# A change to a kernel

A Trainium2 kernel in raw Bass. Each change is traced through the code before it is run; then its result is given, and at the end why.

## The inputs

From the reference program:

~~~python
kernel_name = 'mk_cond_resid_d2_seqx_r2_b4e9fa'
~~~

The reference program's inputs, by name, type and shape:

~~~text
x: float32 [8, 512, 512]
cond_256: float32 [8, 128]
mask_SxS_bk1: bool [512, 512]
L0_cond_Wq: float32 [512, 512]
L0_cond_Wk: float32 [512, 512]
L0_cond_Wv: float32 [512, 512]
L0_cond_Wo: float32 [512, 512]
L0_cond_rms_scale: float32 [512]
L0_cond_Wc: float32 [1024, 128]
L0_cond_bc: float32 [1024]
L1_cond_q_right: float32 [4, 128]
L1_cond_spectral_gate: float32 [1, 1, 1, 128]
~~~

## The kernel

This version passes the check below. Parts that the changes do not touch are left out, as marked.

~~~python
from contextlib import ExitStack
import concourse.bass as bass
from concourse import mybir
ALU = mybir.AluOpType
ACT = mybir.ActivationFunctionType
AX_X = mybir.AxisListType.X
F32 = mybir.dt.float32
F32R = mybir.dt.float32r
BF16 = mybir.dt.bfloat16
U8 = mybir.dt.uint8
P = 128
B, S, E = 8, 512, 512
H, D = 16, 32
C = 128
KC = E // P
TC = S // P
HG = P // D
# ... lines 18 to 29 stand in the diff
def f32(ap):
# ... lines 31 to 54 stand in the diff
        def sem(name):
            return ctx.enter_context(nc.semaphore(name))
        x_raw = [raw[:, 0], raw[:, 1]]
        w_raw = [raw[:, 2], raw[:, 3]]
# ... lines 59 to 61 left out
        x_lo = sb("x_lo", [P, 2, KC, S], F32R)
        qk_hi = [late[:, j, :].bitcast(F32R) for j in range(4)]
        qk_lo = [late[:, 4 + j, :].bitcast(F32R) for j in range(4)]
        v_out = sb("v_out", [P, 4, E], F32)
# ... lines 66 to 73 stand in the diff
        nan_part = sb("nan_part", [P, 1], F32)
# ... lines 75 to 82 left out
        mod = sb("mod", [B, 2 * E], F32)
        quat = sb("quat", [P, 12, C], F32)
        square = sb("square", [P, 12, C], F32)
# ... lines 86 to 88 left out
        left = w_raw[0].rearrange("p k (i d) -> p k i d", i=4)
        right = w_raw[1].rearrange("p k (j d) -> p k j d", j=4)
        mod_ps = ctx.enter_context(nc.psum_tensor("mod_ps", [P, 3, 512], F32))
        loaded = sem("loaded")
# ... lines 93 to 107 left out
        v_stored = [sem(f"v_stored{i}") for i in range(4)]
# ... lines 109 to 115 stand in the diff
            def load_x(b, p):
                sp.dma_start(x_raw[p], xT[b].rearrange("(k p) t -> p k t", p=P)).then_inc(x_in[p], 16)
            def load_w(n):
                sp.dma_start(w_raw[n % 2], wT[W_ORDER[n]].rearrange("(k p) e -> p k e", p=P)).then_inc(w_in[n % 2], 16)
            for k in range(KC):
                sp.dma_start(w_raw[0][:, k], wT[W_ORDER[0]][k * P:(k + 1) * P, :]).then_inc(first_in[k], 16)
                sp.dma_start(x_raw[0][:, k], xT[0, k * P:(k + 1) * P, :]).then_inc(first_in[k], 16)
            load_w(1)
# ... lines 124 to 130 stand in the diff
            sp.dma_start(gate_b[:, :], gate.partition_broadcast(P)).then_inc(loaded, 16)
            sp.dma_start(wc[:, :], wcT).then_inc(loaded, 16)
            sp.dma_start(bc8[:, :], bc.partition_broadcast(B)).then_inc(loaded, 16)
            sp.dma_start(rms8[:, :], rms_scale.partition_broadcast(B)).then_inc(loaded, 16)
# ... lines 135 to 140 left out
            def store_qk(b, which, g):
                sp.wait_ge(qk_lo_ready, QKT * b + NG * which + g + 1)
                to = scr["qk"[which]][b * NG + g]
# ... lines 144 to 174 left out
        def _(act):
# ... lines 176 to 183 left out
            def batch(b, p, more, first=False):
# ... lines 185 to 192 left out
                for m in range(QKT):
# ... lines 194 to 196 left out
                    act.activation(qk_hi[m % 4], proj[:, m % 4, :], ACT.Copy,
                                   scale=QSCALE if m < NG else 1.0).then_inc(qk_hi_ready, 1)
# ... lines 199 to 212 left out
        def _(dve):
# ... lines 214 to 234 left out
            done = [0]
            def link(ins):
                done[0] += 1
                ins.then_inc(dve_step, 1)
# ... lines 239 to 245 stand in the diff
            link(dve.tensor_scalar(row_nan[:, :], row_nan[:, :], 0.0, None, ALU.mult))
            dve.tensor_reduce(nan_part[:, :], row_nan[:, :], AX_X, ALU.add).then_inc(nan_ready, 1)
            dve.wait_ge(sig_exp, 1)
            link(dve.tensor_scalar(c_sig[:, :], c_sig[:, :], 1.0, None, ALU.add))
# ... lines 250 to 263 left out
        def _(pe):
            def passes(out, hi, lo, other_hi, other_lo, first=False):
                for k in range(KC):
# ... lines 267 to 270 left out
                    last = pe.matmul(out, lo(k), other_hi(k), start=False, stop=(k == KC - 1))
                last.then_inc(projected, 1)
            def batch(b, p, first=False):
                for c in range(VT):
# ... lines 275 to 279 left out
                    passes(proj[:, c, :], lambda k: x_hi[:, p, k, t], lambda k: x_lo[:, p, k, t],
                           lambda k: w_hi[2][:, k, :], lambda k: w_lo[2][:, k, :],
                           first=first and c == 0)
# ... lines 283 to 305 left out
        def _(pool):
            done = [0]
            def link(ins):
                done[0] += 1
                ins.then_inc(pool_step, 1)
                pool.wait_ge(pool_step, done[0])
# ... lines 312 to 343 left out
            for k in range(4):
                for j in range(4):
                    q, sign = by_right[k][j]
                    last = pool.tensor_scalar(right[:, k, j, :], quat[:, 8 + q, :], float(sign), 0.0, ALU.mult, ALU.add)
            link(last)
            for k in range(4):
                to = rot if k == 0 else term
                for j in range(4):
                    last = pool.tensor_tensor(to[:, j], left[:, k], right[:, k, j, :].unsqueeze(1).to_broadcast([P, 4, C]),
                                              ALU.mult)
                link(last)
                if k > 0:
                    link(pool.tensor_tensor(rot[:, :, :, :], rot[:, :, :, :], term[:, :, :, :], ALU.add))
# ... lines 357 to 363 stand in the diff
        def ps(name, shape):
# ... lines 365 to 380 stand in the diff
        o_lo = sb("o_lo", [P, 2, NG, S], F32R)
        mod = sb("mod_b", [P, 2, 2 * E])
        x_s = late[:, 4:6, :]
        scaled = sb("scaled", [P, E])
        junk = sb("junk", [P, E], BF16)
# ... lines 386 to 390 left out
        tail_inv_rms = sb("tail_inv_rms", [P, TC])
# ... lines 392 to 414 stand in the diff
        scaled_ready = sem("scaled_ready")
# ... lines 416 to 437 stand in the diff
        tail_mean, tail_rstd = sem("tail_mean"), sem("tail_rstd")
        tail_shifted, tail_summed = sem("tail_shifted"), sem("tail_summed")
# ... lines 440 to 464 stand in the diff
                sp.dma_start(mod[:, b % 2], mod_scr[b].partition_broadcast(P)).then_inc(mod_in[b % 2], 16)
            def load_x(b, c):
                if TC * b + c >= 2:
                    sp.wait_ge(rotated, TC * b + c - 1)
                sp.dma_start(x_s[:, c % 2], x[b, c * P:(c + 1) * P, :]).then_inc(x_in[c % 2], 16)
# ... lines 470 to 502 stand in the diff
            for j in range(2):
                sp.wait_ge(stored[j], 16 * CHUNKS // 2)
            for c in range(TC):
# ... lines 506 to 644 stand in the diff
                    dve.wait_ge(mod_in[b % 2], 16 * (b // 2 + 1))
                dve.wait_ge(squared, m + 1)
                if m > 0:
                    dve.wait_ge(summed, m)
                dve.tensor_tensor(scaled[:, :], y_ps[:, :], mod[:, b % 2, E:], ALU.mult).then_inc(scaled_ready, 1)
            def residual(m):
                c = m % TC
                dve.wait_ge(scaled_ready, m + 1)
                dve.wait_ge(rstd_ready, m + 1)
# ... lines 654 to 694 stand in the diff
                dve.wait_ge(tail_mixed, i + 1)
                dve.tensor_tensor(tail_mix[:, 0:2, :], tail_mix[:, 0:2, :], tail_mix[:, 2:4, :],
                                  ALU.add).then_inc(tail_paired, 1)
                dve.wait_ge(tail_paired, i + 1)
# ... lines 699 to 718 stand in the diff
            for c in (2, 3):
# ... lines 720 to 738 stand in the diff
                if m > 0:
                    act.wait_ge(squared, m)
                if m >= 2:
# ... lines 742 to 765 stand in the diff
            def split(u):
# ... lines 767 to 773 stand in the diff
                                   ALU.subtract).then_inc(o_ready, 1)
            def shift(m):
                b, c = m // TC, m % TC
                if c == 0:
                    pool.wait_ge(mod_in[b % 2], 16 * (b // 2 + 1))
                pool.wait_ge(x_in[c % 2], 16 * (m // 2 + 1))
                pool.tensor_tensor(x_s[:, c % 2], x_s[:, c % 2], mod[:, b % 2, 0:E], ALU.add).then_inc(shifted, 1)
# ... lines 781 to 786 stand in the diff
                if m >= 2:
                    pool.wait_ge(summed, m - 1)
                pool.tensor_tensor(rstd[:, c % 2:c % 2 + 1], mean_sq[:, c % 2:c % 2 + 1], neg_half[:, :],
                                   ALU.pow).then_inc(rstd_ready, 1)
            def rotate(m):
                c = m % TC
                pool.wait_ge(summed, m + 1)
                if m >= 2:
                    pool.wait_ge(stored[c % 2], 16 * (m // 2))
                if m >= 1:
                    pool.wait_ge(rotated, m)
                rotation_products(pool, mix, x_s[:, c % 2]).then_inc(mixing, 1)
                pool.wait_ge(mixing, m + 1)
                pool.tensor_tensor(mix[:, 0:2, :], mix[:, 0:2, :], mix[:, 2:4, :], ALU.add).then_inc(paired, 1)
                pool.wait_ge(paired, m + 1)
# ... lines 802 to 810 stand in the diff
                if u > 0:
                    split(u - 1)
                if u > NG:
                    rotate(u - NG - 1)
                if u >= NG:
# ... lines 816 to 822 stand in the diff
                    pool.tensor_tensor(tail_x[c], tail_x[c], mod[:, 1, 0:E], ALU.add).then_inc(tail_shifted, 1)
                cols = slice(2 * pair, 2 * pair + 2)
                pool.wait_ge(tail_squared, 2 * pair + 2)
                pool.tensor_scalar(tail_mean_sq[:, cols], tail_sum_sq[:, cols], 1.0 / E, RMS_EPS,
                                   ALU.mult, ALU.add).then_inc(tail_mean, 1)
                pool.wait_ge(tail_mean, pair + 1)
# ... lines 829 to 842 stand in the diff
    with ExitStack() as ctx:
# ... lines 844 to 850 stand in the diff
            pass
# ... lines 852 to 860 stand in the diff
    from concourse.bass_utils import run_bass_kernel_spmd
    def laid(a):
        return np.ascontiguousarray(a)
    nc = bacc.Bacc("TRN2", target_bir_lowering=False, num_devices=1)
    x, cond = np.asarray(inputs["x"]), np.asarray(inputs["cond_256"])
    arrays = {
        "x": laid(x),
        "xT": laid(x.transpose(0, 2, 1)),
# ... lines 869 to 875 stand in the diff
        "woT": laid(np.asarray(inputs["L0_cond_Wo"]).T),
        "rms_scale": laid(inputs["L0_cond_rms_scale"]),
        "wcT": laid(np.asarray(inputs["L0_cond_Wc"]).T),
        "bc": laid(inputs["L0_cond_bc"]),
        "q_right": laid(np.asarray(inputs["L1_cond_q_right"]).reshape(-1)),
        "gate": laid(np.asarray(inputs["L1_cond_spectral_gate"]).reshape(-1)),
    }
# ... lines 883 to 889 stand in the diff
    return r.results[0]["out_0"]
~~~

## The check

Each version is built for the chip and then run in the instruction-level simulator with its race detector on. The run must end, and the outputs must be finite and agree with the reference within bounds. A version can fail by a data race, a semaphore race, a deadlock, NaN or inf, wrong values, a read of memory that it has not written, or a refusal by the build. The simulator fills memory that was never written with NaN and refuses most reads of bytes that still belong to an earlier tile. The race detector takes semaphore waits and drains, with what follows from them, as order. Queue order serves between TensorE's matmuls and transposes, except in the row-tile case below; on another engine it does not order a compute instruction's write after an earlier compute instruction's read, whatever the distance. It also counts as data races, when nothing orders them, two engines on one PSUM bank and 32-partition quadrant, reads included; two matmuls from different row tiles of one tiling mode into one bank and quadrant; and two Pool instructions in which different Q7 cores both read or both write the same 16 partitions, the cores being counted from each operand's start partition. A wait on an engine's compute instruction covers its earlier compute instructions. Most reads of SBUF or PSUM bytes last written under another tensor's name are refused, padding included.

## Change 1, to the kernel above

~~~diff
--- before.py
+++ after.py
@@ -18,12 +18,12 @@
 NG = H // HG
 U = B * NG
 TILES = TC * HG
-RB = 3
-RING, BANKS = 12, 3
-AHEAD, TURN_AFTER = 23, 18
-VALUE_AT, PROJECT_AT, SQUARE_AT = 3, 8, 15
-RESCALE_AT, SUMS_AT, VALUES_AT, RESIDUAL_AT = 5, 6, 7, 12
-PAIR_AT, TOTAL_AT = (1, 9), (12, 4)
+N = U * TILES
+RING, SLOTS = 12, HG + 1
+SCORE_AHEAD, MASK_AHEAD, EXP_AHEAD = 10, 6, 4
+VALUE_AT, SCALE_AT, PROJECT_AT = 2, 2, 3
+NORM_AT, INVERT_AT, RESCALE_AT, RESIDUAL_AT, SQUARE_AT = 4, 0, 1, 2, 0
+BURST, SKIPS = 4, (4, 9, 14)
 MASKED = 1e30
 QSCALE = -float(D) ** -0.5
 RMS_EPS, NORM_EPS = 1e-6, 1e-8
@@ -31,24 +31,21 @@
     return ap.bitcast(F32)
 class Rows:
     def __init__(self, nc, ctx, scr):
-        self.q = [ctx.enter_context(nc.sbuf_tensor(f"q_rows{i}", [P, HG, S], F32R)) for i in range(2)]
-        self.k = [ctx.enter_context(nc.sbuf_tensor(f"k_rows{i}", [P, HG, S], F32R)) for i in range(2)]
-        self.q_in = [ctx.enter_context(nc.semaphore(f"q_in{i}")) for i in range(RB)]
-        self.k_in = [ctx.enter_context(nc.semaphore(f"k_in{i}")) for i in range(RB)]
+        self.q = ctx.enter_context(nc.sbuf_tensor("q_rows", [P, 2, HG, S], F32R))
+        self.k = ctx.enter_context(nc.sbuf_tensor("k_rows", [P, 2, HG, S], F32R))
+        self.q_in = [ctx.enter_context(nc.semaphore(f"q_in{i}")) for i in range(2)]
+        self.k_in = [ctx.enter_context(nc.semaphore(f"k_in{i}")) for i in range(2)]
         self.scr = scr
-    def add_third(self, nc, ctx):
-        self.q.append(ctx.enter_context(nc.sbuf_tensor("q_rows2", [P, HG, S], F32R)))
-        self.k.append(ctx.enter_context(nc.sbuf_tensor("k_rows2", [P, HG, S], F32R)))
     def load(self, sp, u):
-        p = u % RB
-        for r in range(3):
+        p = u % 2
+        for r in range(4):
             rows = slice(r * D, (r + 1) * D)
-            sp.dma_start(f32(self.q[p][rows]),
+            sp.dma_start(f32(self.q[rows, p]),
                          self.scr["q"][u, r % 2].rearrange("(i d) t -> d i t", d=D)).then_inc(self.q_in[p], 16)
-            sp.dma_start(f32(self.k[p][rows]),
+            sp.dma_start(f32(self.k[rows, p]),
                          self.scr["k"][u, r // 2].rearrange("(i d) t -> d i t", d=D)).then_inc(self.k_in[p], 16)
-def projections(nc, xT, wT, scr, raw, rows, late, qk_stored, wo_hi, wo_lo, mask, maskT, condT, cond, wcT, bc, rms_scale,
-                q_right, gate, mod_scr, mask_bias, maskT_bias, rot, ident):
+def projections(nc, xT, wT, scr, raw, rows, late, qk_stored, wo_hi, wo_lo, mask, condT, cond, wcT, bc, rms_scale,
+                q_right, gate, mod_scr, mask_bias, rot, ident):
     with ExitStack() as ctx:
         def sb(name, shape, dt):
             return ctx.enter_context(nc.sbuf_tensor(name, shape, dt))
@@ -66,8 +63,6 @@
         proj = ctx.enter_context(nc.psum_tensor("proj", [P, 4, 512], F32))
         mask_words = sb("mask_words", [P, TC, S // 4], mybir.dt.int32)
         mask_u8 = mask_words[:, :, :].bitcast(U8)
-        maskT_words = sb("maskT_words", [P, TC, S // 4], mybir.dt.int32)
-        maskT_u8 = maskT_words[:, :, :].bitcast(U8)
         row_least = sb("row_least", [P, TC], F32)
         row_open = sb("row_open", [P, TC], F32)
         row_nan = sb("row_nan", [P, TC], F32)
@@ -109,7 +104,7 @@
         VT, QKT = TC, 2 * NG
         TASKS = VT + QKT
         W_ORDER = (2, 0, 1, 3)
-        LOADED = 16 * 9
+        LOADED = 16 * 8
         block = ctx.enter_context(nc.Block())
         @block.sync
         def _(sp):
@@ -124,7 +119,6 @@
             sp.wait_ge(first_lo, 2 * KC)
             load_w(2)
             sp.dma_start(mask_words[:, :, :], mask.rearrange("(c p) t -> p c t", p=P)).then_inc(loaded, 16)
-            sp.dma_start(maskT_words[:, :, :], maskT.rearrange("(c p) t -> p c t", p=P)).then_inc(loaded, 16)
             sp.dma_start(cT[:, :], condT).then_inc(loaded, 16)
             sp.dma_start(quat[:, 0:8, :], cond.partition_broadcast(P)).then_inc(loaded, 16)
             sp.dma_start(quat[:, 8:12, :], q_right.partition_broadcast(P)).then_inc(loaded, 16)
@@ -239,7 +233,6 @@
                 dve.wait_ge(dve_step, done[0])
             dve.wait_ge(loaded, LOADED)
             link(dve.tensor_scalar(mask_bias[:, :, :], mask_u8, MASKED, None, ALU.mult))
-            link(dve.tensor_scalar(maskT_bias[:, :, :], maskT_u8, MASKED, None, ALU.mult))
             link(dve.tensor_reduce(row_least[:, :], mask_bias[:, :, :], AX_X, ALU.min))
             link(dve.tensor_scalar(row_open[:, :], row_least[:, :], MASKED / 2, None, ALU.is_lt))
             link(dve.reciprocal(row_nan[:, :], row_open[:, :]))
@@ -357,7 +350,7 @@
             for i in range(4):
                 last = pool.tensor_scalar(rot[:, i, i, :], rot[:, i, i, :], 1.0, 1.0, ALU.mult, ALU.add)
             last.then_inc(rot_ready, 1)
-def attention(nc, x, scr, rows, late, qk_stored, mod_scr, out, mask_bias, maskT_bias, rot, ident, wo_hi, wo_lo):
+def attention(nc, x, scr, rows, late, qk_stored, mod_scr, out, mask_bias, rot, ident, wo_hi, wo_lo):
     with ExitStack() as ctx:
         def sb(name, shape, dt=F32):
             return ctx.enter_context(nc.sbuf_tensor(name, shape, dt))
@@ -365,16 +358,12 @@
             return ctx.enter_context(nc.psum_tensor(name, shape, F32))
         def sem(name):
             return ctx.enter_context(nc.semaphore(name))
-        rows.add_third(nc, ctx)
         v_sb = sb("v_sb", [P, 2, TC, E])
-        weights = sb("weights", [P, RING, S])
-        least = sb("least", [P, 2, TC, HG])
-        least_parts = sb("least_parts", [P, TC, P])
-        least_rows = sb("least_rows", [2 * HG, S])
-        pair_sum = sb("pair_sum", [P, HG, S])
-        ones = sb("ones", [P, D])
-        sums_T = sb("sums_T", [P, S // D, D])
-        inv = sb("inv", [P, S // D])
+        probs = sb("probs", [P, RING, S])
+        turned_probs = sb("turned_probs", [P, SLOTS, TC, S])
+        den = sb("den", [P, 2, HG, TC])
+        least = sb("least", [P, 2, TILES])
+        inv = sb("inv", [P, HG, TC])
         inv_T = sb("inv_T", [P, S])
         o_T = sb("o_T", [P, 2, S])
         o_hi = sb("o_hi", [P, 2, NG, S], F32R)
@@ -392,23 +381,19 @@
         neg_half = sb("minus_half", [P, 1])
         mix = late[:, 0:4, :]
         acc = late[:, 6:8, :]
-        row_ps = ps("row_ps", [P, 2, 512])
-        score_ps = ps("score_ps", [P, BANKS, 512])
+        score_ps = ps("score_ps", [P, 4, 512])
+        turn_ps = ps("turn_ps", [P, 2, 512])
         value_ps = ps("value_ps", [P, 512])
-        sum_ps = ps("sum_ps", [P, 512])
         y_ps = ps("y_ps", [P, 512])
         v_in = [sem(f"v_in{i}") for i in range(2)]
         mod_in = [sem(f"mod_in{i}") for i in range(2)]
         x_in = [sem(f"xc_in{i}") for i in range(2)]
         stored = [sem(f"stored{i}") for i in range(2)]
-        least_in = [sem(f"least_in{i}") for i in range(RB)]
-        consts_set, minus_set, banks_set = sem("consts_set"), sem("minus_set"), sem("banks_set")
-        row_filled, row_taken = sem("row_filled"), sem("row_taken")
-        hi_split, parts_ready = sem("hi_split"), sem("parts_ready")
-        mask_set, scored, exped = sem("mask_set"), sem("scored"), sem("exped")
-        valued, paired_up, totalled = sem("valued"), sem("paired_up"), sem("totalled")
-        sums_turned, inverted, inv_turned = sem("sums_turned"), sem("inverted"), sem("inv_turned")
-        o_scaled, o_hi_ready, o_ready = sem("o_scaled"), sem("o_hi_ready"), sem("o_ready")
+        scored, masked, exped, turned = sem("scored"), sem("masked"), sem("exped"), sem("turned")
+        out_act, out_dve = sem("out_act"), sem("out_dve")
+        inverted, scale_turned, scale_out = sem("inverted"), sem("scale_turned"), sem("scale_out")
+        valued, normed = sem("valued"), sem("normed")
+        o_hi_ready, o_ready = sem("o_hi_ready"), sem("o_ready")
         y_ready = sem("y_ready")
         squared = sem("squared")
         mean_ready, rstd_ready = sem("mean_ready"), sem("rstd_ready")
@@ -416,22 +401,34 @@
         shifted = sem("shifted")
         summed = sem("summed")
         half_set = sem("half_set")
+        passed = sem("passed")
         mixing = sem("mixing")
         paired = sem("paired")
         rotated = sem("rotated")
+        def place(n):
+            return n + (n + TILES - SCALE_AT) // TILES - 1
+        def scale_place(u):
+            return place(TILES * (u + 1) + SCALE_AT - 1) + 1
+        AT = {place(n): n for n in range(N)}
+        def by_act(n):
+            return n % 2 == 1
+        def place_free(eng, at):
+            if at in AT and by_act(AT[at]):
+                eng.wait_ge(out_act, AT[at] // 2 + 1)
+            elif at in AT:
+                eng.wait_ge(out_dve, AT[at] // 2 + 1)
+            elif at >= 0:
+                eng.wait_ge(scale_out, (at + 1) // (TILES + 1))
+        def take_waits(eng):
+            eng.sem_inc(passed, 1)
         def rotation_products(eng, to, chunk):
             return eng.tensor_tensor(to.rearrange("p j (i d) -> p j i d", i=4), rot[:, :, :, :],
                                      chunk.rearrange("p (j d) -> p j d", j=4).unsqueeze(2).to_broadcast([P, 4, 4, C]),
                                      ALU.mult)
-        def row_place(n):
-            return n + max(0, (n - TURN_AFTER - 1 + TILES) // TILES)
-        def turn_place(u):
-            return min(TILES * u + TURN_AFTER + 1, TILES * U) + u
-        tail_scaled = [weights[:, c, :] for c in range(TC)]
-        tail_out = [weights[:, TC + c, :] for c in range(TC)]
-        tail_mix = weights[:, 2 * TC:3 * TC, :]
+        tail_scaled = [turned_probs[:, 0, c, :] for c in range(TC)]
+        tail_mix = probs[:, 0:TC, :]
+        tail_out = [probs[:, TC + c, :] for c in range(TC)]
         tail_x = [v_sb[:, 0, c, :] for c in range(TC)]
-        tail_y = [row_ps[:, 0, :], row_ps[:, 1, :], score_ps[:, 0, :], score_ps[:, 1, :]]
         tail_in = [sem(f"tail_in{c}") for c in range(TC)]
         tail_stored = [sem(f"tail_stored{c}") for c in range(TC)]
         tail_squared, tail_scaled_ready = sem("tail_squared"), sem("tail_scaled_ready")
@@ -440,25 +437,19 @@
         tail_mixed, tail_paired = sem("tail_mixed"), sem("tail_paired")
         dve_rotated = sem("dve_rotated")
         BY_POOL = 1
-        ROTATED = {0: 1, 2: 2, 3: 3}
+        ROTATED = {0: 2, 2: 3, 3: 4}
         CHUNKS = TC * (B - 1)
-        ALL_VALUED = TC * U
         block = ctx.enter_context(nc.Block())
         @block.sync
         def _(sp):
             def load_unit(u):
-                if u >= RB:
-                    sp.wait_ge(scored, TILES * (u - RB + 1))
+                if u >= 2:
+                    sp.wait_ge(scored, TILES * (u - 1))
                 rows.load(sp, u)
             def load_v(b):
                 if b >= 2:
-                    sp.wait_ge(valued, TC * NG * (b - 1))
+                    sp.wait_ge(valued, NG * (b - 1))
                 sp.dma_start(v_sb[:, b % 2], scr["v"][b].rearrange("c p e -> p c e")).then_inc(v_in[b % 2], 16)
-            def load_least(u):
-                sp.wait_ge(row_taken, turn_place(u) + 1)
-                for i in range(HG):
-                    sp.dma_start(f32(rows.q[u % RB][3 * D:3 * D + 2, i, :]),
-                                 least_rows[2 * i:2 * i + 2, :]).then_inc(least_in[u % RB], 16)
             def load_mod(b):
                 if b >= 2:
                     sp.wait_ge(summed, TC * (b - 1))
@@ -470,33 +461,30 @@
             def store(b, c):
                 sp.wait_ge(rotated, TC * b + c + 1)
                 sp.dma_start(out[b, c * P:(c + 1) * P, :], acc[:, c % 2]).then_inc(stored[c % 2], 16)
+            load_v(0)
             for j in range(4):
                 sp.wait_ge(qk_stored[j], 16 * 4 * B)
-            load_v(0)
-            load_unit(2)
-            load_least(0)
             for u in range(U):
                 b, g = u // NG, u % NG
-                if u + 2 < U and u > 0:
+                if u + 2 < U:
                     load_unit(u + 2)
+                if g == 0:
+                    load_mod(b)
                 if g == 1 and b + 1 < B:
                     load_v(b + 1)
-                if g == 0:
-                    load_mod(b)
-                if u + 1 < U:
-                    load_least(u + 1)
                 if u >= NG + 2:
                     store((u - NG - 2) // NG, (u - NG - 2) % NG)
                 if u >= NG:
                     load_x(b - 1, g)
-            sp.wait_ge(valued, TC * NG * (B - 1))
+            sp.wait_ge(valued, NG * (B - 1))
             for c in range(TC):
                 sp.dma_start(tail_x[c], x[B - 1, c * P:(c + 1) * P, :]).then_inc(tail_in[c], 16)
-            for c in (TC - 2, TC - 1):
-                store(B - 2, c)
+            store(B - 2, TC - 2)
+            sp.wait_ge(dve_rotated, 1)
+            sp.dma_start(out[B - 2, (TC - 1) * P:TC * P, :], acc[:, 1]).then_inc(stored[1], 16)
             for c in (0, 2, BY_POOL, 3):
                 if c == BY_POOL:
-                    sp.wait_ge(rotated, CHUNKS + 1)
+                    sp.wait_ge(rotated, CHUNKS)
                 else:
                     sp.wait_ge(dve_rotated, ROTATED[c])
                 sp.dma_start(out[B - 1, c * P:(c + 1) * P, :], tail_out[c]).then_inc(tail_stored[c], 16)
@@ -506,139 +494,103 @@
                 sp.wait_ge(tail_stored[c], 16)
         @block.tensor
         def _(pe):
-            def row_scores(n):
-                u, c, i = n // TILES, n % TILES // HG, n % HG
+            def score(n):
+                u, i, c = n // TILES, n % TILES // TC, n % TC
                 if n % TILES == 0:
-                    pe.wait_ge(rows.q_in[u % RB], 48 * (u // RB + 1))
-                    pe.wait_ge(rows.k_in[u % RB], 48 * (u // RB + 1))
-                if row_place(n) >= 2:
-                    pe.wait_ge(row_taken, row_place(n) - 1)
-                pe.matmul(row_ps[:, row_place(n) % 2, :], rows.q[u % RB][0:3 * D, i, c * P:(c + 1) * P],
-                          rows.k[u % RB][0:3 * D, i, :], start=True, stop=True).then_inc(row_filled, 1)
-            def turn_least(u):
-                pe.wait_ge(parts_ready, u + 1)
-                pe.wait_ge(row_taken, turn_place(u) - 1)
+                    pe.wait_ge(rows.q_in[u % 2], 64 * (u // 2 + 1))
+                    pe.wait_ge(rows.k_in[u % 2], 64 * (u // 2 + 1))
+                if n >= 4:
+                    pe.wait_ge(masked, n - 3)
+                pe.matmul(score_ps[:, n % 4, :], rows.q[:, u % 2, i, c * P:(c + 1) * P], rows.k[:, u % 2, i, :],
+                          start=True, stop=True).then_inc(scored, 1)
+            def turn(n):
+                pe.wait_ge(exped, n + 1)
+                place_free(pe, place(n) - 2)
+                for j in range(TC):
+                    last = pe.transpose(turn_ps[:, place(n) % 2, j * P:(j + 1) * P], probs[:, n % RING, j * P:(j + 1) * P],
+                                        ident[:, :])
+                last.then_inc(turned, 1)
+            def turn_scale(u):
+                pe.wait_ge(inverted, u + 1)
+                place_free(pe, scale_place(u) - 2)
                 for c in range(TC):
-                    last = pe.transpose(row_ps[:, turn_place(u) % 2, c * P:(c + 1) * P], least_parts[:, c, :], ident[:, :])
-                last.then_inc(row_filled, 1)
-            def score(u, t):
-                j, i = t // HG, t % HG
-                if t == 0:
-                    pe.wait_ge(least_in[u % RB], 64 * (u // RB + 1))
-                    pe.wait_ge(minus_set, RB)
-                pe.wait_ge(mask_set, TILES * u + t + 1)
-                pe.matmul(score_ps[:, (TILES * u + t) % BANKS, :], rows.k[u % RB][0:3 * D + 2, i, j * P:(j + 1) * P],
-                          rows.q[u % RB][0:3 * D + 2, i, :], start=False, stop=True,
-                          skip_group_check=True).then_inc(scored, 1)
-            def value(u, j):
+                    last = pe.transpose(turn_ps[:, scale_place(u) % 2, c * P:(c + 1) * P],
+                                        inv[:, :, c].unsqueeze(2).to_broadcast([P, HG, D]), ident[:, :])
+                last.then_inc(scale_turned, 1)
+            def values(u):
                 b, g = u // NG, u % NG
-                if g == 0 and j == 0:
+                if g == 0:
                     pe.wait_ge(v_in[b % 2], 16 * (b // 2 + 1))
-                pe.wait_ge(exped, TILES * u + HG * (j + 1))
-                if j == 0 and u > 0:
-                    pe.wait_ge(o_scaled, u)
-                for i in range(HG):
-                    h = HG * g + i
-                    last = pe.matmul(value_ps[i * D:(i + 1) * D, :], v_sb[:, b % 2, j, h * D:(h + 1) * D],
-                                     weights[:, (TILES * u + HG * j + i) % RING, :], start=(j == 0), stop=(j == TC - 1))
+                pe.wait_ge(out_act, TILES // 2 * (u + 1))
+                pe.wait_ge(out_dve, TILES // 2 * (u + 1))
+                if u > 0:
+                    pe.wait_ge(normed, u)
+                for j in range(TC):
+                    for i in range(HG):
+                        h = HG * g + i
+                        last = pe.matmul(value_ps[i * D:(i + 1) * D, :], v_sb[:, b % 2, j, h * D:(h + 1) * D],
+                                         turned_probs[:, (HG * u + i) % SLOTS, j, :], start=(j == 0), stop=(j == TC - 1))
                 last.then_inc(valued, 1)
-            def total(u, half):
-                pe.wait_ge(paired_up, 2 * u + half + 1)
-                if half == 0 and u > 0:
-                    pe.wait_ge(sums_turned, u)
-                for i in range(HG):
-                    last = pe.matmul(sum_ps[i * D:(i + 1) * D, :], ones[:, :], pair_sum[:, i, :],
-                                     start=(half == 0), stop=(half == 1))
-                last.then_inc(totalled, 1)
-            def project(m, part, to=None):
+            def project(m, part, y):
                 b, c = m // TC, m % TC
                 k, way = part // 3, part % 3
-                if part % 3 == 0:
+                if way == 0:
                     pe.wait_ge(o_ready, NG * b + k + 1)
-                if part == 0 and to is None and m > 0:
+                if part == 0 and 0 < m < CHUNKS:
                     pe.wait_ge(scaled_ready, m)
                 t = slice(c * P, (c + 1) * P)
                 left = o_lo if way == 2 else o_hi
                 right = wo_lo if way == 1 else wo_hi
-                last = pe.matmul(y_ps[:, :] if to is None else to, left[:, b % 2, k, t], right[:, k, :], start=(part == 0), stop=(part == 11))
+                last = pe.matmul(y, left[:, b % 2, k, t], right[:, k, :], start=(part == 0), stop=(part == 11))
                 if part == 11:
                     last.then_inc(y_ready, 1)
-            for k in range(BANKS):
-                last = pe.matmul(score_ps[:, k, :], wo_hi[:, 0, 0:P], wo_hi[:, 0, :], start=True, stop=True)
-            last.then_inc(banks_set, 1)
-            pe.wait_ge(consts_set, 2)
-            for n in range(AHEAD):
-                row_scores(n)
-                if n == TURN_AFTER:
-                    turn_least(0)
-            for u in range(U):
-                for t in range(TILES):
-                    n = TILES * u + t + AHEAD
-                    if n < TILES * U:
-                        row_scores(n)
-                    if n % TILES == TURN_AFTER % TILES and u + 1 < U:
-                        turn_least(u + 1)
-                    score(u, t)
-                    if t % HG == VALUE_AT and TILES * u + t >= HG + VALUE_AT:
-                        done = TILES * u + t - HG - VALUE_AT
-                        value(done // TILES, done % TILES // HG)
-                    if t == TOTAL_AT[1] and u > 0:
-                        total(u - 1, 1)
-                    if t == TOTAL_AT[0]:
-                        total(u, 0)
-                    if u >= NG and PROJECT_AT <= t < PROJECT_AT + 6:
-                        for part in (2 * (t - PROJECT_AT), 2 * (t - PROJECT_AT) + 1):
-                            project(u - NG, part)
-            value(U - 1, TC - 1)
-            total(U - 1, 1)
-            pe.wait_ge(exped, TILES * U)
-            for c in range(TC):
-                for part in range(12):
-                    project(CHUNKS + c, part, tail_y[c])
+            for n in range(SCORE_AHEAD):
+                score(n)
+            for n in range(N):
+                u, t = n // TILES, n % TILES
+                if t == VALUE_AT and u > 0:
+                    values(u - 1)
+                    turn_scale(u - 1)
+                if n + SCORE_AHEAD < N:
+                    score(n + SCORE_AHEAD)
+                if u >= NG and 0 <= t - PROJECT_AT < 12:
+                    project(u - NG, t - PROJECT_AT, y_ps[:, :])
+                turn(n)
+            values(U - 1)
+            turn_scale(U - 1)
+            for parts in (range(9), range(9, 12)):
+                for c in range(TC):
+                    for part in parts:
+                        project(CHUNKS + c, part, score_ps[:, c, :])
         @block.vector
         def _(dve):
-            def row_least(n):
-                u, c, i = n // TILES, n % TILES // HG, n % HG
-                dve.wait_ge(row_filled, row_place(n) + 1)
-                if n % TILES == 0 and u >= 2:
-                    dve.wait_ge(parts_ready, u - 1)
-                bank = row_ps[:, row_place(n) % 2, :]
-                dve.tensor_tensor_reduce(bank, bank, mask_bias[:, c, :], 1.0, 3e38, ALU.add, ALU.min,
-                                         least[:, u % 2, c, i:i + 1]).then_inc(row_taken, 1)
-            def split_least(u):
-                dve.wait_ge(row_taken, row_place(TILES * u + TILES - 1) + 1)
+            def mask(n):
+                c = n % TC
+                dve.wait_ge(scored, n + 1)
+                if n >= RING:
+                    dve.wait_ge(turned, n - RING + 1)
+                take_waits(dve)
+                dve.tensor_tensor_reduce(probs[:, n % RING, :], score_ps[:, n % 4, :], mask_bias[:, c, :], 1.0, 3e38,
+                                         ALU.add, ALU.min,
+                                         least[:, n // TILES % 2, n % TILES:n % TILES + 1]).then_inc(masked, 1)
+            def invert(u):
+                dve.wait_ge(exped, TILES * (u + 1))
                 if u > 0:
-                    dve.wait_ge(row_filled, turn_place(u - 1) + 1)
-                dve.tensor_copy(least_parts[:, :, 0:2 * HG:2].bitcast(F32R), least[:, u % 2]).then_inc(hi_split, 1)
-                dve.wait_ge(hi_split, u + 1)
-                dve.tensor_tensor(least_parts[:, :, 1:2 * HG:2].bitcast(F32R), least[:, u % 2],
-                                  least_parts[:, :, 0:2 * HG:2], ALU.subtract).then_inc(parts_ready, 1)
-            def take_rows(u):
-                dve.wait_ge(row_filled, turn_place(u) + 1)
-                if u > 0:
-                    dve.wait_ge(least_in[(u - 1) % RB], 64 * ((u - 1) // RB + 1))
-                dve.tensor_copy(least_rows[:, :], row_ps[0:2 * HG, turn_place(u) % 2, :]).then_inc(row_taken, 1)
-            def turn_sums(u):
-                dve.wait_ge(totalled, 2 * (u + 1))
-                dve.transpose(sums_T[:, :, :].rearrange("p n d -> p (n d)"), sum_ps[:, :]).then_inc(sums_turned, 1)
-                dve.wait_ge(sums_turned, u + 1)
-                dve.reciprocal(inv[:, :], sums_T[:, :, 0]).then_inc(inverted, 1)
-            def pair_up(n):
-                dve.wait_ge(exped, 2 * HG * (n + 1))
-                if n > 0:
-                    dve.wait_ge(totalled, n)
-                first, second = 2 * HG * n % RING, (2 * HG * n + HG) % RING
-                dve.tensor_tensor(pair_sum[:, :, :], weights[:, first:first + HG, :], weights[:, second:second + HG, :],
-                                  ALU.add).then_inc(paired_up, 1)
-            def scale_values(u):
-                dve.wait_ge(valued, TC * (u + 1))
-                dve.wait_ge(inverted, u + 1)
-                dve.transpose(inv_T[:, :].rearrange("p (n d) -> p n d", d=D),
-                              inv[:, :].unsqueeze(2).to_broadcast([P, S // D, D])).then_inc(inv_turned, 1)
-                dve.wait_ge(inv_turned, u + 1)
+                    dve.wait_ge(scale_turned, u)
+                dve.reciprocal(inv[:, :, :], den[:, u % 2]).then_inc(inverted, 1)
+            def move_out(n):
+                h = n // TC
+                dve.wait_ge(turned, n + 1)
+                if h >= SLOTS:
+                    dve.wait_ge(valued, (h - SLOTS) // HG + 1)
+                dve.tensor_copy(turned_probs[:, h % SLOTS, :, n % TC * P:(n % TC + 1) * P],
+                                turn_ps[:, place(n) % 2, :].rearrange("p (j t) -> p j t", j=TC)).then_inc(out_dve, 1)
+            def norm(u):
+                dve.wait_ge(valued, u + 1)
+                dve.wait_ge(scale_out, u + 1)
                 if u >= 2:
                     dve.wait_ge(o_ready, u - 1)
-                dve.tensor_tensor(o_T[:, u % 2], value_ps[:, :], inv_T[:, :], ALU.mult).then_inc(o_scaled, 1)
+                dve.tensor_tensor(o_T[:, u % 2], value_ps[:, :], inv_T[:, :], ALU.mult).then_inc(normed, 1)
             def rescale(m):
                 b = m // TC
                 if m % TC == 0:
@@ -654,41 +606,32 @@
                 dve.wait_ge(shifted, m + 1)
                 dve.scalar_tensor_tensor(x_s[:, c % 2], scaled[:, :], rstd[:, c % 2:c % 2 + 1], x_s[:, c % 2],
                                          ALU.mult, ALU.add).then_inc(summed, 1)
-            dve.memset(ones[:, :], 1.0).then_inc(consts_set, 1)
-            dve.memset(least_parts[:, :, :], 0.0).then_inc(consts_set, 1)
-            dve.wait_ge(consts_set, 2)
-            for n in range(AHEAD):
-                row_least(n)
-                if n == TILES - 1:
-                    split_least(0)
-                if n == TURN_AFTER:
-                    take_rows(0)
-            for u in range(U):
-                for t in range(TILES):
-                    n = TILES * u + t + AHEAD
-                    if n < TILES * U:
-                        row_least(n)
-                    if n % TILES == TILES - 1 and u + 1 < U:
-                        split_least(n // TILES)
-                    if n % TILES == TURN_AFTER % TILES and u + 1 < U:
-                        take_rows(u + 1)
-                    if t in PAIR_AT and TILES * u + t > TILES // 2:
-                        pair_up(2 * u + PAIR_AT.index(t) - 1)
-                    if t == RESCALE_AT and u > NG:
-                        rescale(u - NG - 1)
-                    if t == SUMS_AT and u > 0:
-                        turn_sums(u - 1)
-                    if t == VALUES_AT and u > 0:
-                        scale_values(u - 1)
-                    if t == RESIDUAL_AT and u > NG:
-                        residual(u - NG - 1)
-            pair_up(2 * U - 1)
+            done = 0
+            for n in range(MASK_AHEAD):
+                mask(n)
+            done = MASK_AHEAD
+            for n in range(N):
+                u, t = n // TILES, n % TILES
+                if t == INVERT_AT and u > 0:
+                    invert(u - 1)
+                for _ in range(BURST if t == VALUE_AT else 0 if t in SKIPS else 1):
+                    if done < N:
+                        mask(done)
+                    done += 1
+                if t == RESCALE_AT and u > NG:
+                    rescale(u - NG - 1)
+                if t == RESIDUAL_AT and u > NG:
+                    residual(u - NG - 1)
+                if t == NORM_AT and u > 0:
+                    norm(u - 1)
+                if not by_act(n - 1) and n > 0:
+                    move_out(n - 1)
+            invert(U - 1)
             rescale(CHUNKS - 1)
-            turn_sums(U - 1)
-            scale_values(U - 1)
             residual(CHUNKS - 1)
+            norm(U - 1)
             def rotate(i, chunk, to):
-                dve.wait_ge(valued, ALL_VALUED)
+                dve.wait_ge(turned, N)
                 if i > 0:
                     dve.wait_ge(dve_rotated, i)
                 rotation_products(dve, tail_mix, chunk).then_inc(tail_mixed, 1)
@@ -699,20 +642,24 @@
                 dve.tensor_tensor(to, tail_mix[:, 0, :], tail_mix[:, 1, :], ALU.add).then_inc(dve_rotated, 1)
             def tail_rescale(c):
                 dve.wait_ge(tail_squared, c + 1)
-                dve.tensor_tensor(tail_scaled[c], tail_y[c], mod[:, 1, E:], ALU.mult).then_inc(tail_scaled_ready, 1)
+                dve.tensor_tensor(tail_scaled[c], score_ps[:, c, :], mod[:, 1, E:], ALU.mult).then_inc(tail_scaled_ready, 1)
             def tail_residual(c):
                 dve.wait_ge(tail_rstd, c // 2 + 1)
                 dve.wait_ge(tail_shifted, c + 1)
                 dve.scalar_tensor_tensor(tail_x[c], tail_scaled[c], tail_inv_rms[:, c:c + 1], tail_x[c],
                                          ALU.mult, ALU.add).then_inc(tail_summed, 1)
+            dve.wait_ge(summed, CHUNKS)
+            dve.wait_ge(stored[1], 16 * (CHUNKS // 2 - 1))
+            rotate(0, x_s[:, 1], acc[:, 1])
             dve.wait_ge(mod_in[1], 16 * (B // 2))
+            dve.wait_ge(valued, U)
             for c in (0, 1):
                 tail_rescale(c)
             dve.wait_ge(tail_scaled_ready, 2)
             for c in (1, 0):
                 tail_residual(c)
             dve.wait_ge(tail_summed, 2)
-            rotate(0, tail_x[0], tail_out[0])
+            rotate(1, tail_x[0], tail_out[0])
             for c in (2, 3):
                 tail_rescale(c)
             dve.wait_ge(tail_scaled_ready, 4)
@@ -720,19 +667,30 @@
                 tail_residual(c)
             dve.wait_ge(tail_summed, 4)
             for c in (2, 3):
-                rotate(c - 1, tail_x[c], tail_out[c])
+                rotate(c, tail_x[c], tail_out[c])
         @block.scalar
         def _(act):
-            def set_mask(n):
-                if n >= BANKS:
-                    act.wait_ge(exped, n - BANKS + 1)
-                act.activation(score_ps[:, n % BANKS, :], maskT_bias[:, n % TILES // HG, :], ACT.Copy).then_inc(mask_set, 1)
             def exp(n):
-                act.wait_ge(scored, n + 1)
-                if n >= RING:
-                    act.wait_ge(valued, (n - RING) // HG + 1)
-                    act.wait_ge(paired_up, (n - RING) // (2 * HG) + 1)
-                act.activation(weights[:, n % RING, :], score_ps[:, n % BANKS, :], ACT.Exp, scale=-1.0).then_inc(exped, 1)
+                u, i, c = n // TILES, n % TILES // TC, n % TC
+                act.wait_ge(masked, n + 1)
+                if n % TILES == 0 and u >= 2:
+                    act.wait_ge(inverted, u - 1)
+                act.activation(probs[:, n % RING, :], probs[:, n % RING, :], ACT.Exp,
+                               bias=least[:, u % 2, n % TILES:n % TILES + 1], scale=-1.0,
+                               accum_out=den[:, u % 2, i, c:c + 1]).then_inc(exped, 1)
+            def move_out(n):
+                h = n // TC
+                act.wait_ge(turned, n + 1)
+                if h >= SLOTS:
+                    act.wait_ge(valued, (h - SLOTS) // HG + 1)
+                act.activation(turned_probs[:, h % SLOTS, :, n % TC * P:(n % TC + 1) * P],
+                               turn_ps[:, place(n) % 2, :].rearrange("p (j t) -> p j t", j=TC),
+                               ACT.Copy).then_inc(out_act, 1)
+            def move_scale(u):
+                act.wait_ge(scale_turned, u + 1)
+                if u > 0:
+                    act.wait_ge(normed, u)
+                act.activation(inv_T[:, :], turn_ps[:, scale_place(u) % 2, :], ACT.Copy).then_inc(scale_out, 1)
             def square(m):
                 c = m % TC
                 act.wait_ge(y_ready, m + 1)
@@ -742,24 +700,31 @@
                     act.wait_ge(mean_ready, m - 1)
                 act.activation(junk[:, :], y_ps[:, :], ACT.Square,
                                accum_out=sum_sq[:, c % 2:c % 2 + 1]).then_inc(squared, 1)
-            act.wait_ge(banks_set, 1)
-            for n in range(BANKS):
-                set_mask(n)
-            for u in range(U):
-                for t in range(TILES):
-                    n = TILES * u + t
-                    exp(n)
-                    if n >= 1 and n + BANKS - 1 < TILES * U:
-                        set_mask(n + BANKS - 1)
-                    if t == SQUARE_AT and u >= NG:
-                        square(u - NG)
+            for n in range(EXP_AHEAD):
+                exp(n)
+            done = EXP_AHEAD
+            for n in range(N):
+                u, t = n // TILES, n % TILES
+                for _ in range(BURST if t == VALUE_AT else 0 if t in SKIPS else 1):
+                    if done < N:
+                        exp(done)
+                    done += 1
+                if t == SQUARE_AT and u > NG:
+                    square(u - NG - 1)
+                if t == SCALE_AT and u > 0:
+                    move_scale(u - 1)
+                if by_act(n - 1) and n > 0:
+                    move_out(n - 1)
+            move_out(N - 1)
+            square(CHUNKS - 1)
+            move_scale(U - 1)
             for c in range(TC):
                 act.wait_ge(y_ready, CHUNKS + c + 1)
                 if c == 0:
                     act.wait_ge(squared, CHUNKS)
                 else:
                     act.wait_ge(tail_squared, c)
-                act.activation(junk[:, :], tail_y[c], ACT.Square,
+                act.activation(junk[:, :], score_ps[:, c, :], ACT.Square,
                                accum_out=tail_sum_sq[:, c:c + 1]).then_inc(tail_squared, 1)
         @block.gpsimd
         def _(pool):
@@ -767,7 +732,8 @@
                 b, g = u // NG, u % NG
                 if g == 0 and b >= 2:
                     pool.wait_ge(y_ready, TC * (b - 1))
-                pool.wait_ge(o_scaled, u + 1)
+                pool.wait_ge(normed, u + 1)
+                take_waits(pool)
                 pool.tensor_copy(o_hi[:, b % 2, g, :], o_T[:, u % 2]).then_inc(o_hi_ready, 1)
                 pool.wait_ge(o_hi_ready, u + 1)
                 pool.tensor_tensor(o_lo[:, b % 2, g, :], o_T[:, u % 2], f32(o_hi[:, b % 2, g, :]),
@@ -781,6 +747,7 @@
             def rms(m):
                 c = m % TC
                 pool.wait_ge(squared, m + 1)
+                take_waits(pool)
                 pool.tensor_scalar(mean_sq[:, c % 2:c % 2 + 1], sum_sq[:, c % 2:c % 2 + 1], 1.0 / E, RMS_EPS,
                                    ALU.mult, ALU.add).then_inc(mean_ready, 1)
                 pool.wait_ge(mean_ready, m + 1)
@@ -802,9 +769,6 @@
                 pool.tensor_tensor(acc[:, c % 2], mix[:, 0, :], mix[:, 1, :], ALU.add).then_inc(rotated, 1)
             pool.memset(neg_half[:, :], -0.5).then_inc(half_set, 1)
             pool.wait_ge(half_set, 1)
-            for i in range(RB):
-                pool.memset(f32(rows.k[i][3 * D:3 * D + 2, :, :]), -1.0).then_inc(minus_set, 1)
-                pool.wait_ge(minus_set, i + 1)
             for u in range(U):
                 if u > NG:
                     rms(u - NG - 1)
@@ -816,7 +780,6 @@
                     shift(u - NG)
             rms(CHUNKS - 1)
             split(U - 1)
-            rotate(CHUNKS - 1)
             for pair in range(2):
                 for c in (2 * pair, 2 * pair + 1):
                     pool.wait_ge(tail_in[c], 16)
@@ -829,14 +792,14 @@
                 pool.tensor_tensor(tail_inv_rms[:, cols], tail_mean_sq[:, cols],
                                    neg_half[:, :].to_broadcast([P, 2]), ALU.pow).then_inc(tail_rstd, 1)
             pool.wait_ge(tail_summed, 1)
-            pool.wait_ge(rotated, CHUNKS)
+            pool.wait_ge(rotated, CHUNKS - 1)
             rotation_products(pool, mix, tail_x[BY_POOL]).then_inc(mixing, 1)
-            pool.wait_ge(mixing, CHUNKS + 1)
+            pool.wait_ge(mixing, CHUNKS)
             pool.tensor_tensor(mix[:, 0:2, :], mix[:, 0:2, :], mix[:, 2:4, :], ALU.add).then_inc(paired, 1)
-            pool.wait_ge(paired, CHUNKS + 1)
-            pool.wait_ge(valued, ALL_VALUED)
+            pool.wait_ge(paired, CHUNKS)
+            pool.wait_ge(turned, N)
             pool.tensor_tensor(tail_out[BY_POOL], mix[:, 0, :], mix[:, 1, :], ALU.add).then_inc(rotated, 1)
-def program(nc, x, xT, cond, condT, mask, maskT, wT, rms_scale, wcT, bc, q_right, gate, out):
+def program(nc, x, xT, cond, condT, mask, wT, rms_scale, wcT, bc, q_right, gate, out):
     scr = {n: nc.dram_tensor(f"{n}_scratch", (B * NG, 2, P, S), F32, kind="Internal").ap() for n in "qk"}
     scr["v"] = nc.dram_tensor("v_scratch", (B, TC, P, E), F32, kind="Internal").ap()
     mod_scr = nc.dram_tensor("mod_scratch", (B, 2 * E), F32, kind="Internal").ap()
@@ -844,7 +807,6 @@
         wo_hi = ctx.enter_context(nc.sbuf_tensor("wo_hi", [P, KC, E], F32R))
         wo_lo = ctx.enter_context(nc.sbuf_tensor("wo_lo", [P, KC, E], F32R))
         mask_bias = ctx.enter_context(nc.sbuf_tensor("mask_bias", [P, TC, S], BF16))
-        maskT_bias = ctx.enter_context(nc.sbuf_tensor("maskT_bias", [P, TC, S], BF16))
         rot = ctx.enter_context(nc.sbuf_tensor("rot", [P, 4, 4, C], F32))
         ident = ctx.enter_context(nc.sbuf_tensor("ident", [P, P], F32))
         with nc.sbuf_tensor("raw", [P, 4, KC, S], F32) as raw:
@@ -852,9 +814,9 @@
         rows = Rows(nc, ctx, scr)
         late = ctx.enter_context(nc.sbuf_tensor("late", [P, 8, 512], F32))
         qk_stored = [ctx.enter_context(nc.semaphore(f"qk_stored{i}")) for i in range(4)]
-        projections(nc, xT, wT, scr, raw, rows, late, qk_stored, wo_hi, wo_lo, mask, maskT, condT, cond, wcT, bc,
-                    rms_scale, q_right, gate, mod_scr, mask_bias, maskT_bias, rot, ident)
-        attention(nc, x, scr, rows, late, qk_stored, mod_scr, out, mask_bias, maskT_bias, rot, ident, wo_hi, wo_lo)
+        projections(nc, xT, wT, scr, raw, rows, late, qk_stored, wo_hi, wo_lo, mask, condT, cond, wcT, bc, rms_scale,
+                    q_right, gate, mod_scr, mask_bias, rot, ident)
+        attention(nc, x, scr, rows, late, qk_stored, mod_scr, out, mask_bias, rot, ident, wo_hi, wo_lo)
 def kernel(**inputs):
     import numpy as np
     import concourse.bacc as bacc
@@ -869,7 +831,6 @@
         "cond": laid(cond.reshape(-1)),
         "condT": laid(cond.T),
         "mask": laid(np.asarray(inputs["mask_SxS_bk1"]).view(np.int32)),
-        "maskT": laid(laid(np.asarray(inputs["mask_SxS_bk1"]).T).view(np.int32)),
         "wqT": laid(np.asarray(inputs["L0_cond_Wq"]).T),
         "wkT": laid(np.asarray(inputs["L0_cond_Wk"]).T),
         "wvT": laid(np.asarray(inputs["L0_cond_Wv"]).T),
@@ -883,7 +844,7 @@
     dram = {n: nc.dram_tensor(f"in_{n}", a.shape, mybir.dt.from_np(a.dtype), kind="ExternalInput").ap()
             for n, a in arrays.items()}
     out = nc.dram_tensor("out_0", (B, S, E), F32, kind="ExternalOutput").ap()
-    program(nc, dram["x"], dram["xT"], dram["cond"], dram["condT"], dram["mask"], dram["maskT"],
+    program(nc, dram["x"], dram["xT"], dram["cond"], dram["condT"], dram["mask"],
             [dram["wqT"], dram["wkT"], dram["wvT"], dram["woT"]], dram["rms_scale"], dram["wcT"], dram["bc"],
             dram["q_right"], dram["gate"], out)
     r = run_bass_kernel_spmd(nc, [{f"in_{n}": a for n, a in arrays.items()}], core_ids=[0])
~~~

### Trace

1. Hunks in order.
 - Constants: N=512, RING=12, SLOTS=5, aheads 10/6/4, SCALE_AT=2, BURST=4, SKIPS (4,9,14).
 - Rows: `q_rows`, `k_rows` become [P,2,HG,S], four DMAs per tensor and load instead of three.
 - Projections: maskT buffers, DMA and scaling go; LOADED drops to 16*8.
 - Attention buffers: `probs`, `turned_probs`, `den`, `least`, `inv`. PSUM is `score_ps` 4 banks, `turn_ps` 2, `value_ps` 1, `y_ps` 1. New semaphores include `out_act`, `out_dve`, `scale_turned`, `scale_out`, `passed`.
 - Helpers `place`, `scale_place`, `AT`, `place_free`, `take_waits`.
 - Sync: unit, v and tail loads and stores renumbered. PE: score, turn, turn_scale, values, project. DVE: mask, invert, move_out, norm, tail. ACT: exp, move_out, move_scale. Pool: waits, last chunk moved to DVE.
 - Program and host: maskT arguments removed.

2. Rows. `rows.load` issues four DMAs per tensor, 64 per semaphore, and PE waits `64 * (u // 2 + 1)`. Unit u+2 waits `scored >= 16*(u+1)`, the last reader of that slot. The earlier loads of units 0 and 1 are in left-out lines. LOADED: one DMA is removed from nine, and the constant follows.

3. Space. Outer: wo 16384, mask_bias 4096, rot 8192, ident 512, rows 32768, late 16384 = 78336. Attention: v_sb 16384, probs 24576, turned_probs 40960, den 128, least 128, inv 64, inv_T 2048, o_T 4096, o_hi and o_lo 32768, mod 8192, scaled 2048, junk 1024 = 132416. Total is 210752 plus a few small vectors, against about 208 KiB in the Trainium skill's SBUF page. It fits on the printed lines. PSUM is 4+2+1+1 = 8 banks.

4. Score and probs rings. `score(n)` waits `masked >= n-3`, so mask(n-4) has left the bank. `mask(n)` waits `turned >= n-11`, so turn(n-12) has read the slot. exp works in place after `masked >= n+1`. `least` of unit u-2 is long consumed, since turned implies exped. `den` is guarded by `inverted >= u-1`. The ring closes.

5. Progress of the masks: DVE count is 6, then 7, 8, 12 at n=2, 13 at n=3, 13 at n=4, 17 at n=8, 21 at n=13, 22 at n=15, so 16 per unit. PE score(n+10) needs masked n+7. At n=14 the move_out needs masked 20 and the count is 21; at n=16 it needs 22 and has 23. No stall there.

6. Turn banks at the start. place(0) = 0+14//16-1 = -1, place(1)=0, place(2)=2, place(3)=3. Place 1 is empty, so turn(3) in bank 1 calls `place_free(1)`, which waits `scale_out >= 2//17 = 0`. Does anything order it after move_out(0), which reads bank 1? turn(2) waits `out_act >= 1`; ACT's move_out(1) follows exp(9), which waits `masked >= 10`; mask(9) is on DVE behind move_out(0). A wait on an engine's compute instruction covers its earlier compute instructions, so this closes.

7. Middle trip, u=1. place(16)=16, place(17)=17, place(18)=19, scale_place(0)=place(17)+1=18. At n=18 PE runs values(0): `out_act >= 8`, `out_dve >= 8`, met by move_outs 15 and 14. turn_scale(0) waits `inverted >= 1` and place 16, that is out_dve >= 9, met by move_out(16) at DVE n=17. Then turn(18) waits place 17 (out_act >= 9, move_out(17) at ACT n=18, behind move_scale(0), whose scale_turned is already given). turn(19) waits place 18: `scale_out >= 19//17 = 1`, correct. The steady state runs.

8. turned_probs: head h waits `valued >= (h-5)//4+1`. h=5 (tile 20) needs 1, issued at PE n=18; h=9 (tile 36) needs 2, issued at n=34. Closed. The norm chain: values(u) waits normed u, given at DVE 16u+4. `inv_T` is written after normed u and read after scale_out u+1. Closed.

9. `passed` is incremented by DVE and Pool, but no printed line waits on it, so no wait can be met by either.

10. Last trip. After the loop PE runs `values(U - 1)` then `turn_scale(U - 1)` with u=31. values(31) needs out_act 256 (final `move_out(N - 1)`) and out_dve 256 (move_out(510) at n=511); both arrive. `inverted >= 32` comes from `invert(U - 1)`, after exped 512.
 Then `place_free(pe, scale_place(31) - 2)`. scale_place(31) = place(16*32+1)+1. place(513) = 513 + 527//16 - 1 = 513+32-1 = 544, so scale_place is 545 and the argument is 543.
 Is 543 in AT? `AT = {place(n): n for n in range(N)}` ends at n=511: place(511) = 511 + 525//16 - 1 = 542. Place 543 belongs to n=512, which does not exist. So both AT branches fail and the last one is taken: `eng.wait_ge(scale_out, (at + 1) // (TILES + 1))` = 544//17 = 32, exactly.

11. Who raises scale_out to 32? Only `move_scale`, once per call: u-1 = 0..30 in the loop gives 31, and `move_scale(U - 1)` gives the 32nd. That call first does `act.wait_ge(scale_turned, u + 1)` = 32. scale_turned reaches 32 only by turn_scale(31)'s last transpose, which sits behind the wait on scale_out 32. PE waits on ACT and ACT on PE: a cycle on every schedule. In earlier units the argument 17(u+1)-1 is a real tile (u=0: 16; u=30: 526 = place(496)), so only the last unit hits it.

12. What hangs behind it: DVE norm(31) needs scale_out 32, Pool split(31) needs normed 32, PE's tail projections come after the wait. Nothing offers another increment. The remaining tail lines need not be reached: score banks for the tail, `project` waits and DVE rotate(0) show no earlier fault by brief look.

13. Weighing: no race, space or value fault emerged before this point. The broadcast stationary operand of turn_scale, a [P,HG,D] view with a step of 0, is a small doubt at the build. The cycle at turn_scale(31) is certain from the printed arithmetic, so the run is forecast to stop there without ending.

Verdict before the run: it deadlocks (chance of passing: 3 in 100).

### Result

The version was refused by the build.

~~~text
AssertionError: matmul: the stationary operand (lhsT) lowers to [[16, 128], [4, 4], [0, 32]], which must be a [K, M] pattern with exactly one free dimension (got 3 dims including the partition dim); slice or rearrange lhsT so its free dims merge (the compiler back end: "RHS AP can only have one free dimension")
  line 819, in program: attention(nc, x, scr, rows, late, qk_stored, mod_scr, out, mask_bias, rot, ident, wo_hi, wo_lo)
  line 495, in attention: @block.tensor
  line 553, in _: turn_scale(u - 1)
  line 517, in turn_scale: last = pe.transpose(turn_ps[:, scale_place(u) % 2, c * P:(c + 1) * P],
~~~

## Trying a fix

The message refuses the transpose in `turn_scale`. Its stationary operand `inv[:, :, c].unsqueeze(2).to_broadcast([P, HG, D])` lowers to 128 partitions of step 16, then `[4, 4]` for the heads and `[0, 32]` for the copies. Four heads of step TC=4 and 32 copies of step 0 cannot merge, so two free dimensions remain where one is allowed. Step 13 held this only as a doubt. A repair must give each matmul one free dimension; one head at a time does so without a wide buffer in nearly full SBUF. Steps 10 and 11 name a second fault, mended too: `scale_place(31)` is 545, so `place_free` gets 543, outside `AT`, and waits for `scale_out` 32, which needs this transpose. The last scale must follow place 542 directly.

~~~diff
--- before.py
+++ after.py
@@ -409,5 +409,5 @@
             return n + (n + TILES - SCALE_AT) // TILES - 1
         def scale_place(u):
-            return place(TILES * (u + 1) + SCALE_AT - 1) + 1
+            return min(place(TILES * (u + 1) + SCALE_AT - 1), place(N - 1)) + 1
         AT = {place(n): n for n in range(N)}
         def by_act(n):
@@ -515,6 +515,7 @@
                 place_free(pe, scale_place(u) - 2)
                 for c in range(TC):
-                    last = pe.transpose(turn_ps[:, scale_place(u) % 2, c * P:(c + 1) * P],
-                                        inv[:, :, c].unsqueeze(2).to_broadcast([P, HG, D]), ident[:, :])
+                    for i in range(HG):
+                        last = pe.matmul(turn_ps[i * D:(i + 1) * D, scale_place(u) % 2, c * P:(c + 1) * P],
+                                         inv[:, i, c:c + 1].to_broadcast([P, D]), ident[:, :], start=True, stop=True)
                 last.then_inc(scale_turned, 1)
             def values(u):
~~~

Each stationary operand is now 128 partitions by 32 copies of step 0, and each output takes one quadrant, as in `values`; the identity product keeps the old layout. All matmuls use one row tile. `scale_place(31)` becomes 543, so `place_free(541)` waits for `out_dve` 256, already given by tile 510; earlier scale places stand. Risks are a refusal of the step-0 operand, of `sem_inc`, or of the total 210752 plus small vectors, and a race hidden by the refusal. Chance of passing: 72 in 100.

The patched version passed the check.

The run confirms that the patched version builds, ends and agrees with the reference; it was not run on a chip. Both faults are cured without an added semaphore or buffer. `turn_scale` now issues 16 matmuls a unit in place of 4 transposes, still on PE. Neither hunk was tested alone, so the `min` in `scale_place` rests on the arithmetic. The printed lines show no other place to mend.

## Why change 1 failed

Two free dimensions with counts above 1 merge only when the outer step equals the inner step times its count; here 4 is not 0 × 32. That one free dimension is the limit comes from the message. Before the change, the broadcast `inv` was an input of `dve.transpose` in `scale_values`, not a stationary operand, and PE's own `turn_least` transposed `least_parts[:, c, :]`, whose P elements are contiguous.

The second fault, which the refusal hid, has its own rule: a wait must be met without the instruction that it holds back. The last branch of `place_free` takes any place from 0 up that is outside `AT` for a scale's place. The empty place 1 causes no hang, since its wait is for a count of 0 (the order after `move_out(0)` comes from the chain in step 6); the empty place 543 asks for the count that only the last scale itself brings.

On a chip. The build refuses this version, so no program exists and nothing reaches a chip.

The trace in hindsight. Step 7 ran `turn_scale(0)` for its waits only and took the operand as legal. Step 13 named the view and called it "a small doubt at the build" without working out its pattern. Writing out its steps should have come first, since a build refusal comes before any wait is executed.

The cycle of steps 10 and 11 recounts correctly, but the unpatched program was never built, so it was not run. The forecast of step 13 that the run would stop at `turn_scale(31)`, and the verdict of a deadlock, were therefore wrong: the build stopped at the first call, `turn_scale(u - 1)` in the loop. In the patched version `scale_place(31)` is place(511) + 1 = 543. The place to free is then 541 = place(510), whose wait `out_dve` 256 is met by `move_out(510)`. Step 3's total of 210752 bytes also recounts.

To carry over. When a change passes a sliced or broadcast view as the stationary operand of a matmul or transpose, write out its [step, count] pairs and check that the free dimensions merge into one. Settle that before tracing semaphores, because a build refusal comes before every hang.
